# A change to a kernel

A Trainium2 kernel in raw Bass. Each change is traced through the code before it is run; then its result is given, and at the end why.

## The inputs

From the reference program:

~~~python
kernel_name = 'mk_seq_postln_d1_jaxref_r8_f17f9a'
_drawn_inputs = setup_inputs
def setup_inputs(seed: int=0):
    np.random.seed(seed)
    _w = jnp.asarray
    def _L0_attn_setup():
        import jax, jax.numpy as jnp
        import numpy as np
        H, KV, HD, HID = (32, 8, 128, 512)
        THETA, FACTOR, HI_FF, LO_FF, ORIG_MAX = (500000.0, 8.0, 4.0, 1.0, 1024)
        def _llama3_inv_freq():
            inv = 1.0 / THETA ** (np.arange(0, HD, 2, dtype=np.float64) / HD)
            wavelen = 2.0 * np.pi / inv
            low_wl = ORIG_MAX / LO_FF
            high_wl = ORIG_MAX / HI_FF
            smooth = (ORIG_MAX / wavelen - LO_FF) / (HI_FF - LO_FF)
            scaled = np.where(wavelen > low_wl, inv / FACTOR, inv)
            mid = (wavelen <= low_wl) & (wavelen >= high_wl)
            scaled = np.where(mid, (1 - smooth) * inv / FACTOR + smooth * inv, scaled)
            return scaled.astype(np.float32)
        def _rope_cos_sin(T):
            inv = _llama3_inv_freq()
            pos = np.arange(T, dtype=np.float32)
            freqs = pos[:, None] * inv[None, :]
            emb = np.concatenate([freqs, freqs], axis=-1)
            return (jnp.asarray(np.cos(emb)), jnp.asarray(np.sin(emb)))
        def _rotate_half(x):
            x1, x2 = jnp.split(x, 2, axis=-1)
            return jnp.concatenate([-x2, x1], axis=-1)
        key = jax.random.key(seed)
        ks = jax.random.split(key, 5)
        s = 1.0 / np.sqrt(HID)
        return {'x': jax.random.normal(ks[0], (1, 256, HID), jnp.float32), 'wq': jax.random.normal(ks[1], (HID, H * HD), jnp.float32) * s, 'wk': jax.random.normal(ks[2], (HID, KV * HD), jnp.float32) * s, 'wv': jax.random.normal(ks[3], (HID, KV * HD), jnp.float32) * s, 'wo': jax.random.normal(ks[4], (H * HD, HID), jnp.float32) * s}
    _L0_attn_in = _L0_attn_setup()
    def _L0_ffn_setup():
        import jax, jax.numpy as jnp
        import numpy as np
        RMS_EPS = 1e-05
        key = jax.random.key(seed)
        k1, k2, k3, k4 = jax.random.split(key, 4)
        B, S, H, I = (1, 256, 512, 1792)
        x = jax.random.normal(k1, (B, S, H), dtype=jnp.float32)
        ln_w = jnp.ones((H,), dtype=jnp.float32)
        gate_w = jax.random.normal(k2, (I, H), dtype=jnp.float32) * 0.02
        up_w = jax.random.normal(k3, (I, H), dtype=jnp.float32) * 0.02
        down_w = jax.random.normal(k4, (H, I), dtype=jnp.float32) * 0.02
        return {'x': x, 'ln_w': ln_w, 'gate_w': gate_w, 'up_w': up_w, 'down_w': down_w}
    _L0_ffn_in = _L0_ffn_setup()
    _d = {'L0_attn_x': _L0_attn_in['x'], 'L0_attn_wq': _L0_attn_in['wq'], 'L0_attn_wk': _L0_attn_in['wk'], 'L0_attn_wv': _L0_attn_in['wv'], 'L0_attn_wo': _L0_attn_in['wo'], 'L0_ffn_ln_w': _L0_ffn_in['ln_w'], 'L0_ffn_gate_w': _L0_ffn_in['gate_w'], 'L0_ffn_up_w': _L0_ffn_in['up_w'], 'L0_ffn_down_w': _L0_ffn_in['down_w']}
    _x0 = _d['L0_attn_x']
    _d['L0_attn_x'] = jax.random.normal(jax.random.fold_in(jax.random.key(seed), 1), (1, 1024, 512), dtype=_x0.dtype)
    del _x0
    return _d
def setup_inputs(seed=0):
    import zlib
    import numpy as np
    out = dict(_drawn_inputs(seed))
    spreads = {'L0_ffn_ln_w': (1.0, 0.2)}
    factors = {}
    for name, (base, spread) in spreads.items():
        noise = np.random.default_rng([zlib.crc32(name.encode()), seed]).standard_normal(out[name].shape)
        drawn = base * np.exp(spread * noise) if base else spread * noise
        out[name] = jnp.asarray(drawn.astype(out[name].dtype))
    for name, factor in factors.items():
        out[name] = (out[name] * factor).astype(out[name].dtype)
    return out
~~~

## The kernel

This version passes the check below. Parts that the changes do not touch are left out, as marked.

~~~python
from contextlib import ExitStack
import concourse.bass as bass
from concourse import mybir
F32 = mybir.dt.float32
F32R = mybir.dt.float32r
BF16 = mybir.dt.bfloat16
ALU = mybir.AluOpType
ACT = mybir.ActivationFunctionType
AX = mybir.AxisListType
P = 128
HEADS, KV_HEADS, HD = 32, 8, 128
T, HID, INTER = 1024, 512, 1792
REP = HEADS // KV_HEADS
NT = T // P
NC = HID // P
HALF = T // 2
HT = NT // 2
# ... lines 18 to 21 left out
SCALAR_TILES = NT - 1
WARM_UP = 9
MASKED = 3.0e38
QB = P // 4
PITCH = (3, 7)
UNITS = (13, 29)
SENT = ((0, 1), (2, 3), (4, 5), (6,), (7,))
ADDS_BEFORE = 2
KV_AT = {(1, 2): ("k", 0), (2, 2): ("k", 1), (3, 2): ("v", 0), (4, 2): ("v", 1)}
class Tally:
    PER = {
        "tile": REP * NT,
        "head": REP, "pt0": REP * 2, "pt1": REP * 3,
        "x": REP * 4 + 6,
        "ring": REP * 4 + 4,
        "copy": REP * 2 + 4,
        "split": REP * 2,
# ... lines 39 to 45 stand in the diff
        "wq": REP, "wo": REP, "wkv": 2,
        "stats": 0,
    }
    def __init__(self):
        self.n = dict.fromkeys(self.PER, 0)
        self.marks = {}
        self.group = 0
    def __getitem__(self, kind):
        return self.n[kind] + self.PER[kind] * self.group
    def at(self, kind, local):
        return local + self.PER[kind] * self.group
    def mark(self, name, kind):
        self.marks[name] = (kind, self.n[kind])
    def marked(self, name):
        return self.at(*self.marks[name])
    def add(self, kind, count=1):
        self.n[kind] += count
    def enter(self, group):
        self.group = group
    def leave(self, iterations):
        self.group = 0
        for kind, per in self.PER.items():
            self.n[kind] += per * (iterations - 1)
        for name, (kind, local) in self.marks.items():
            self.marks[name] = (kind, local + self.PER[kind] * (iterations - 1))
# ... lines 71 to 96 left out
def ropes_due(stage, j, i, last=False):
    def projected(ago):
        jj, ii = divmod(j * NT + i - ago, NT)
        return [unit for unit in (finished(jj, ii, last) if jj >= 0 else []) if unit[0] in "qk"]
    before = sum(len(projected(later)) for later in range(1, ROPE_STEPS[stage]))
    return [unit + (before, before + len(projected(0))) for unit in projected(ROPE_STEPS[stage])]
FIRST_HEAD = [(0, i) for i in range(NT)]
LOOP_STEPS = [(j, i) for j in range(1, REP + 1) for i in range(NT)]
LAST_STEPS = [(j, i) for j in range(1, REP - 2) for i in range(NT)]
LATE = [(2, 0), (2, 1), (2, 2), (2, 3), (2, 4), (2, 5), (3, 0), (3, 1), (3, 2), (3, 3), (2, 6), (2, 7),
        (3, 4), (3, 5), (3, 6), (3, 7)]
LATE_EXTRAS = {0: ("q", 0, 3, 0, NC), 3: ("pv", 1, 1, 0, HT), 4: ("pv", 1, 1, HT, NT), 5: ("q", 1, 3, 0, NC),
               7: ("pv", 0, 2, 0, HT), 13: ("pv", 0, 3, 0, HT)}
LATE_ROWS = {1: (1, (0, 1)), 2: (1, (2, 3)), 6: (1, (4, 5)), 7: (1, (6, 7)), 9: (2, (0, 1)), 10: (2, (2, 3)),
             14: (3, (0, 1, 2, 3))}
LATE_HIGH = {0: (3, 1), 1: (4, 1), 3: (0, 2), 5: (1, 2), 7: (2, 2), 9: (0, 3), 11: (1, 3), 12: (3, 2), 13: (4, 2)}
LATE_FIRST = (5, 11)
# ... lines 114 to 119 stand in the diff
    return [(kind, half, head)] if end == products(kind, half) else []
def score_chunks(i):
    width = P * (i + 1)
    if width <= 512:
        return [(0, 0, width)]
    return [(0, 0, width // 2), (512, width // 2, width // 2)]
def layer_kernel(nc, x, x_t, wq, wk, wv, wo, ln_w, gate_t, up_t, down_t, cos_t, sin_t, out):
    x_v = x.rearrange("b (i p) d -> p (b i) d", p=P)
    out_v = out.rearrange("b (i p) d -> p (b i) d", p=P)
    wq_v = wq.rearrange("(c p) n -> p c n", p=P)
    wk_v = wk.rearrange("(c p) n -> p c n", p=P)
    wv_v = wv.rearrange("(c p) n -> p c n", p=P)
    ln_w_v = ln_w.rearrange("(c p) -> p c", p=P)
    x_t_v = x_t.rearrange("(c p) t -> p c t", p=P)
    gate_v = gate_t.rearrange("(c p) i -> p c i", p=P)
    up_v = up_t.rearrange("(c p) i -> p c i", p=P)
    down_v = down_t.rearrange("(n p) k -> p n k", p=P)
    with ExitStack() as ctx:
        def sb(name, shape, dt=F32):
            return ctx.enter_context(nc.sbuf_tensor(name, [P] + shape, dt))
        def sem(name):
            return ctx.enter_context(nc.semaphore(name))
        y = sb("y", [NT, HID])
        xT_hi, xT_lo = sb("xT_hi", [NC, T], F32R), sb("xT_lo", [NC, T], F32R)
        PT_hi = [sb(f"PT_hi{h}", [4, UNITS[h] * QB], F32R) for h in range(2)]
        PT_lo = [sb(f"PT_lo{h}", [4, UNITS[h] * QB], F32R) for h in range(2)]
        turned = [sb(f"turned{h}", [4, UNITS[h] * QB]) for h in range(2)]
        Q_hi, Q_lo = sb("Q_hi", [T], F32R), sb("Q_lo", [T], F32R)
        K_hi, K_lo = sb("K_hi", [2, T], F32R), sb("K_lo", [2, T], F32R)
        V_hi, V_lo = sb("V_hi", [NT, HD], F32R), sb("V_lo", [NT, HD], F32R)
        O_hi, O_lo = sb("O_hi", [T], F32R), sb("O_lo", [T], F32R)
        V_stage = sb("V_stage", [T])
        cos_sin = sb("cos_sin", [2, T])
        cos_sb, sin_sb = cos_sin[:, 0], cos_sin[:, 1]
        wq_raw, wq_hi, wq_lo = sb("wq_raw", [NC, HD]), sb("wq_hi", [NC, HD], F32R), sb("wq_lo", [NC, HD], F32R)
        wkv_raw, wo_raw = sb("wkv_raw", [NC, HD]), sb("wo_raw", [NC, HD])
        wkv_hi, wkv_lo = sb("wkv_hi", [NC, HD], F32R), sb("wkv_lo", [NC, HD], F32R)
        wo_hi, wo_lo = sb("wo_hi", [2, HID], F32R), sb("wo_lo", [2, HID], F32R)
        probs = sb("probs", [2, T])
        qk_raw, rope_s = sb("qk_raw", [2, HALF]), sb("rope_s", [2, HALF])
        ident, mask = sb("ident", [P]), sb("mask", [T], BF16)
        neg_max = sb("neg_max", [4])
        row_sum, row_rcp = sb("row_sum", [2, NT]), sb("row_rcp", [2, NT])
# ... lines 163 to 168 stand in the diff
        table_scratch = sb("table_scratch", [1])
        def flat(tensor):
            dims = "abc"[:len(tensor.shape) - 1]
            return tensor[:] if len(dims) == 1 else tensor[:].rearrange(f"p {' '.join(dims)} -> p ({' '.join(dims)})")
        def part(tensor, at, shape):
            size = shape[0] * shape[1]
            return flat(tensor)[:, at:at + size].rearrange("p (a b) -> p a b", b=shape[1])
        gT = [[flat(a)[:, c * 2 * P:(c + 1) * 2 * P] for a in pair for c in range(2)]
              for pair in ((wq_hi, wkv_hi), (wq_lo, wkv_lo))]
        uT = [[flat(t[0])[:, c * 2 * P:(c + 1) * 2 * P] for c in range(NC)] for t in (PT_hi, PT_lo)]
        uT_flat = [flat(t[0])[:, 0:NC * 2 * P] for t in (PT_hi, PT_lo)]
        dT, last_dT = [[part(t, 0, (2, HID)) for t in pair] for pair in ((O_hi, O_lo), (Q_hi, Q_lo))]
        act = [part(t, 0, (2, T)) for t in (K_hi, K_lo)]
        gate_raw, up_raw = part(turned[0], 0, (NC, 2 * P)), part(cos_sin, 0, (NC, 2 * P))
        nx = [a[:, k] for a in (qk_raw, rope_s) for k in range(2)] + \
             [flat(turned[1])[:, k * HID:(k + 1) * HID] for k in (4, 5, 6)] + [sin_sb[:, 0:HID]]
# ... lines 185 to 198 left out
        sum_v, sum_w = qk_raw[:, 0], qk_raw[:, 1]
# ... lines 200 to 203 left out
        S = ctx.enter_context(nc.psum_tensor("S", [P, 2, T], F32))
        ACC = ctx.enter_context(nc.psum_tensor("ACC", [P, 4, HALF], F32))
        block_banks = [S[:, k // 2, (k % 2) * HALF:(k % 2 + 1) * HALF] for k in range(4)]
        xbank = [[S[:, c // 2, (c % 2) * HALF:(c % 2 + 1) * HALF] for c in range(NC)],
                 [ACC[:, c] for c in range(NC)]]
# ... lines 209 to 216 left out
                return units[:, :, at:at + (count - 1) * PITCH[half] + rows, :].rearrange("p a r i -> p a (r i)")
            whole = units[:, :, at:at + count * PITCH[half], :].rearrange("p a (u r) i -> p a u (r i)", u=count)
            return whole[:, :, :, 0:rows * QB]
        def sources(j):
            return late_PT if j == REP - 1 else (PT_hi, PT_lo)
        def by_query(tensor, half):
            return tensor[:, half * HALF:(half + 1) * HALF].rearrange("p (u a i) -> p a u i", u=HT, a=4)
        def by_block(bank):
            return ACC[:, bank].rearrange("p (a u i) -> p a u i", a=4, u=HT)
        x_in, x_t_in = sem("x_in"), [sem(f"x_t_in{part}") for part in range(len(X_PARTS))]
        table_in, ln_w_in = [sem(f"table_in{h}") for h in range(2)], sem("ln_w_in")
        wq_in, wkv_in, wo_in = sem("wq_in"), sem("wkv_in"), sem("wo_in")
        first_wk_in, first_wv_in = sem("first_wk_in"), sem("first_wv_in")
        gate_in, up_in, down_in = sem("gate_in"), sem("up_in"), sem("down_in")
        blocks_in = [sem(f"blocks_in{m}") for m in range(2)]
        block_sum_done = [sem(f"block_sum_done{m}") for m in range(2)]
# ... lines 233 to 238 stand in the diff
        x_sum_done, x_sum_hi_done = sem("x_sum_done"), sem("x_sum_hi_done")
        x_sum_lo_done = [sem(f"x_sum_lo_done{m}") for m in range(2)]
        block_done = sem("block_done")
        first_block_done = sem("first_block_done")
        mix_done = sem("mix_done")
        mult_done = sem("mult_done")
        const_done = sem("const_done")
        w_hi_done = sem("w_hi_done")
        wq_done, wkv_done, wo_done = sem("wq_done"), sem("wkv_done"), sem("wo_done")
        fw_hi_done, fw_lo_done = sem("fw_hi_done"), sem("fw_lo_done")
        xt_done, xt_hi_done, xt_lo_done = sem("xt_done"), sem("xt_hi_done"), sem("xt_lo_done")
        score_done = sem("score_done")
        max_done = sem("max_done")
        exp_done = sem("exp_done")
        turn_done = sem("turn_done")
        pt_in = [sem(f"pt_in{k}") for k in range(len(SENT))]
# ... lines 255 to 258 left out
        copy_done = sem("copy_done")
        split_hi_done = sem("split_hi_done")
        split_done = sem("split_done")
        y_done = sem("y_done")
        y_free = sem("y_free")
        rot_in = [sem("rot_in0"), sem("rot_in1")]
        product_done = sem("product_done")
        start_product_done = sem("start_product_done")
        rope_sum_done = sem("rope_sum_done")
        rope_hi_done = sem("rope_hi_done")
        rope_lo_done = sem("rope_lo_done")
# ... lines 270 to 288 left out
        def _(sp):
            sp.dma_start(wq_raw[:], wq_v[:, :, 0:HD]).then_inc(wq_in, 16)
            for arrived, (half, begin, end) in zip(x_t_in, X_PARTS):
                if (half, begin) == (1, 0):
                    sp.dma_start(wkv_raw[:], wk_v[:, :, 0:HD]).then_inc(first_wk_in, 16)
                    sp.dma_start(cos_sb[:, 0:HALF], cos_t[:, 0:HALF]).then_inc(table_in[0], 16)
# ... lines 295 to 306 left out
            def rotate():
                r, h = n.n["rope"] % 2, HD // 2
                n.add("copy")
                sp.wait_ge(copy_done, n["copy"])
                sp.dma_start(rope_s[0:h, r], qk_raw[h:P, r]).then_inc(rot_in[r], 16)
                sp.dma_start(rope_s[h:P, r], qk_raw[0:h, r]).then_inc(rot_in[r], 16)
                n.add("rope")
            def turn_over(k, dest=PT_lo):
                half, tiles = SENT[k][0] // HT, SENT[k]
                cols = slice(tiles[0] % HT * PITCH[half] * QB, (tiles[-1] % HT * PITCH[half] + tiles[-1] + 1) * QB)
                for a in range(4):
                    src = turned[half][a * QB:(a + 1) * QB, :, cols]
                    sp.dma_start(dest[half][:, a, cols].bitcast(F32), src).then_inc(pt_in[k], 16)
            def step(j, i, last=False):
# ... lines 321 to 325 left out
                for kind, _, _ in finished(j, i, last):
                    n.add("rope", kind in "qk")
# ... lines 328 to 330 left out
            for table, source in ((cos_sb, cos_t), (sin_sb, sin_t)):
                sp.dma_start(table[:, HALF:T], source[:, HALF:T]).then_inc(table_in[1], 16)
# ... lines 333 to 370 left out
            def late_step(s):
# ... lines 372 to 381 left out
                n.add("rope", s in (0, 5))
                if s == 12:
# ... lines 384 to 386 left out
                    sp.wait_ge(rope_sum_done, n["rope"])
# ... lines 388 to 390 left out
            def load_blocks(p, m):
                w_v, cols = (gate_v, up_v)[m], [bass.ds(p * 2 * P + i2 * P, P) for i2 in (1, 0)]
                flat_sums = block_sums[m].rearrange("p a b -> p (a b)")
                for k in range(2):
                    dst = flat_sums[:, k * NC * P:(k + 1) * NC * P].rearrange("p (c i) -> p c i", i=P)
                    sp.dma_start(dst, w_v[:, :, cols[k]]).then_inc(blocks_in[m], 16)
# ... lines 397 to 420 left out
        def _(pool):
# ... lines 422 to 430 left out
            for half, begin, end in ((0, 1, 3), (1, 5, 7)):
                nc.gpsimd.memset(turned[half][:, :, begin * QB:end * QB], 0.0).then_inc(const_done, 1)
            def split(kind, raw, hi, lo, done):
                pool.wait_ge(w_hi_done, n["wq"] + n["wo"] + n["wkv"] + 1)
                nc.gpsimd.tensor_tensor(lo, raw, hi.bitcast(F32), ALU.subtract).then_inc(done, 1)
                n.add(kind)
            def split_wq():
                split("wq", flat(wq_raw), flat(wq_hi), flat(wq_lo), wq_done)
            def split_wkv():
                split("wkv", flat(wkv_raw), flat(wkv_hi), flat(wkv_lo), wkv_done)
            def split_first_wv():
                split("wkv", flat(wo_raw), wo_hi[:, 1], wo_lo[:, 1], wkv_done)
            def split_wo():
                slot = n.n["wo"] % 2
                split("wo", flat(wo_raw), wo_hi[:, slot], wo_lo[:, slot], wo_done)
            def rope_sum(half, ago):
# ... lines 447 to 456 stand in the diff
                pool.wait_ge(rope_hi_done, n["rope"] - ago)
                nc.gpsimd.tensor_tensor(lo, qk_raw[:, r], hi.bitcast(F32), ALU.subtract).then_inc(rope_lo_done, 1)
            def k_half(a, slot, half):
                return a[:, bass.ds(slot, 1), half * HALF:(half + 1) * HALF].rearrange("p a b -> p (a b)")
            def qk_halves(kind, half, head, k_slot):
                if kind == "q":
                    return [a[:, half * HALF:(half + 1) * HALF] for a in (Q_hi, Q_lo)]
                return [k_half(a, k_slot, half) for a in (K_hi, K_lo)]
            def pt_low(k):
                half = SENT[k][0] // HT
                pool.wait_ge(pt_hi_done[half], n[f"pt{half}"] + (k - 1 if half else 1))
                lo, hi = of_tiles(PT_lo, SENT[k]), of_tiles(PT_hi, SENT[k])
                nc.gpsimd.tensor_tensor(lo, lo.bitcast(F32), hi.bitcast(F32), ALU.subtract).then_inc(pt_lo_done[half], 1)
                n.add(f"pt{half}", 3 * (k == 3) if half else 1)
            def step(j, i, k_slot, last=False):
                if i == 3:
# ... lines 473 to 487 left out
                for kind, half, head in finished(j, i, last):
                    n.add("rope", kind in "qk")
                    n.add("copy", kind in "qkv")
# ... lines 491 to 499 left out
            pool.wait_ge(rope_lo_done, 4)
            n.add("copy", len(START))
            n.add("rope", 4)
# ... lines 503 to 520 left out
            def late_step(s):
# ... lines 522 to 535 left out
                n.add("rope", s in (0, 5))
                n.add("copy", s in (0, 5))
            for s in range(len(LATE)):
                late_step(s)
            def act_low(u, unit_no):
# ... lines 541 to 543 left out
                nc.gpsimd.tensor_tensor(act[1][:, i2, cols], rope_s[:, u % 2], act[0][:, i2, cols].bitcast(F32),
# ... lines 545 to 551 left out
            def x_left(k):
                dst, (hi, lo) = (x_11, x_21)[k], [t[:, 2 * k:2 * k + 2] for t in new_x[0]]
                pool.wait_ge(xt_lo_done, 2 * NC + 2 * k + 2)
                nc.gpsimd.tensor_tensor(dst, hi.bitcast(F32), lo.bitcast(F32), ALU.add).then_inc(x_left_done, 1)
# ... lines 556 to 611 left out
        def _(act_e):
            n = Tally()
            def exponent(j, i):
# ... lines 615 to 619 left out
                src, dst = S[:, slot, 0:width], probs[:, slot, 0:width]
                if width > 512:
                    src = S[:, slot].rearrange("p (a b) -> p a b", a=2)[:, :, 0:width // 2]
                    dst = dst.rearrange("p (a b) -> p a b", a=2)
                nc.scalar.activation(dst, src, ACT.Exp, bias=neg_max[:, at:at + 1], scale=-1.0,
                                     accum_out=row_sum[:, j % 2, i:i + 1]).then_inc(exp_done, 1)
                n.add("tile")
            def pt_high(k, head, pt=(PT_hi, PT_lo)):
                act_e.wait_ge(pt_in[k], head * 64 + 64)
                nc.scalar.activation(of_tiles(pt[0], SENT[k]), of_tiles(pt[1], SENT[k]).bitcast(F32),
                                     ACT.Copy).then_inc(pt_hi_done[SENT[k][0] // HT], 1)
            def weight_hi(kind, hi, raw, arrived):
                act_e.wait_ge(arrived, (n[kind] - (2 if kind == "wkv" else 0)) * 16 + 16)
                nc.scalar.activation(hi, raw, ACT.Copy).then_inc(w_hi_done, 1)
                n.add(kind)
            def rope_high(hi, ago=0):
                act_e.wait_ge(rope_sum_done, n["rope"] - ago)
# ... lines 637 to 650 stand in the diff
                n.add("copy")
# ... lines 652 to 659 stand in the diff
                    dst, src = by_query(O_hi, half), by_block(n.n["ring"] % 2 * 2)
                    n.add("ring")
                else:
                    dst, src = V_hi[:, half * HT:(half + 1) * HT, :].rearrange("p a b -> p (a b)"), ACC[:, 1 + half * 2]
                nc.scalar.activation(dst, src, ACT.Copy).then_inc(split_hi_done, 1)
                n.add("x")
            def step(j, i, k_slot, last=False):
                if i == HIGH_AT[1][0]:
                    pt_high(1, n["head"])
                exponent(j + (i + 1) // NT, (i + 1) % NT)
                if i == 2:
                    weight_hi("wo", wo_hi[:, n.n["wo"] % 2], flat(wo_raw), wo_in)
                for k, (step_of, ago) in enumerate(HIGH_AT):
                    if i == step_of and j >= ago and k != 1:
                        pt_high(k, n["head"] - ago)
                for kind, half, head in finished(j, i, last):
                    if kind in "qkv":
# ... lines 677 to 683 left out
                if any(kind in "qk" for kind, _, _ in finished(j, i, last)):
# ... lines 685 to 704 left out
            def start_high(u):
                kind, half = START[u]
                cols = slice(half * HALF, (half + 1) * HALF)
                act_e.wait_ge(rope_sum_done, u + 1)
# ... lines 709 to 751 left out
            def late_step(s):
# ... lines 753 to 762 left out
                for kind, half, head in late_finished(s):
# ... lines 764 to 766 left out
                    elif s != 13:
# ... lines 768 to 784 left out
            def silu(p, u):
                act_e.wait_ge(gu_done, p * 4 + (u + 1))
                nc.scalar.activation(qk_raw[:, u % 2], S[:, u % 2, 0:HALF], ACT.Silu).then_inc(silu_done, 1)
            def act_high(p, u):
# ... lines 789 to 791 left out
                nc.scalar.activation(act[0][:, i2, cols], rope_s[:, u % 2], ACT.Copy).then_inc(act_hi_done, 1)
            def blocks_high(p, m, first=False):
# ... lines 794 to 798 left out
                for dst, raw in ((block_a[m][0], block_sums[m][:, 1:4]), (block_s[m][0], block_sums[m][:, 4:8])):
                    nc.scalar.activation(dst.rearrange("p a b -> p (a b)"), raw.rearrange("p a b -> p (a b)"),
# ... lines 801 to 901 left out
        def _(dve):
            n = Tally()
            def maximum(i):
# ... lines 905 to 908 left out
                src = S[:, slot, 0:width]
                if width > 512:
                    src = S[:, slot].rearrange("p (a b) -> p a b", a=2)[:, :, 0:width // 2]
# ... lines 912 to 914 left out
                nc.vector.tensor_tensor_reduce(src, src, bias, scale=1.0, scalar=MASKED, op0=ALU.add, op1=ALU.min,
                                               accum_out=neg_max[:, at:at + 1]).then_inc(max_done, 1)
                n.add("tile")
            def turn(i, tile, sent=()):
# ... lines 919 to 922 left out
                dst = turned[half][:, :, u * PITCH[half] * QB:(u * PITCH[half] + i + 1) * QB]
                src = probs[:, tile % 2, 0:(i + 1) * P]
                nc.vector.transpose(dst.rearrange("p b (r i) -> p r b i", i=QB),
                                    src.rearrange("p (r b i) -> p r b i", b=4, i=QB)).then_inc(turn_done, 1)
# ... lines 927 to 931 left out
            def start_low(k):
                dve.wait_ge(rope_hi_done, k + 1)
                kind, half = START[k]
                cols = slice(half * HALF, (half + 1) * HALF)
                hi, lo = [a[:, cols] for a in (Q_hi, Q_lo)] if kind == "q" else [a[:, 0, cols] for a in (K_hi, K_lo)]
                nc.vector.tensor_tensor(lo, start_c[:, k % 2], hi.bitcast(F32), ALU.subtract).then_inc(rope_lo_done, 1)
            def start_cos(k):
                half, r = START[k][1], k % 2
                dve.wait_ge(copy_done, k + 1)
                if k >= 2:
                    dve.wait_ge(rope_lo_done, k - 1)
                nc.vector.tensor_tensor(start_c[:, r], qk_raw[:, r], cos_sb[:, half * HALF:(half + 1) * HALF],
                                        ALU.mult).then_inc(start_product_done, 1)
            def start_sum(k):
                half, r = START[k][1], k % 2
                dve.wait_ge(rot_in[r], (k // 2 + 1) * 32)
                nc.vector.tensor_tensor(rope_s[:, r], rope_s[:, r], sin_sb[:, half * HALF:(half + 1) * HALF],
                                        ALU.mult).then_inc(start_product_done, 1)
                dve.wait_ge(start_product_done, 2 * k + 2)
                nc.vector.tensor_tensor(start_c[:, r], start_c[:, r], rope_s[:, r], ALU.add).then_inc(rope_sum_done, 1)
            def split_low(kind, half, head):
                dve.wait_ge(split_hi_done, n["split"] + n["turned_v"] + 1)
                if kind == "vt":
                    hi, lo = [a[:, half * HT:(half + 1) * HT, :].rearrange("p a b -> p (a b)") for a in (V_hi, V_lo)]
                    nc.vector.tensor_tensor(lo, ACC[:, 1 + half * 2], hi.bitcast(F32), ALU.subtract).then_inc(y_free, 1)
                    n.add("turned_v")
                    n.add("y")
                    return
                hi, lo = [by_query(a, half) for a in (O_hi, O_lo)]
                nc.vector.tensor_tensor(lo, by_block(n.n["ring"] % 2 * 2), hi.bitcast(F32),
                                        ALU.subtract).then_inc(split_done, 1)
# ... lines 963 to 968 stand in the diff
                n.add("recip")
            def add_rows(t, head):
                dve.wait_ge(y_done, n["y"] + 1)
                dve.wait_ge(rcp_done, n["recip"])
                nc.vector.scalar_tensor_tensor(out=y[:, t, :], in0=ACC[:, 1 + n.n["y"] % 2 * 2],
                                               scalar=row_rcp[:, head % 2, t:t + 1], in1=y[:, t, :],
                                               op0=ALU.mult, op1=ALU.add).then_inc(y_free, 1)
                n.add("y")
            def splits(j, i, last=False):
# ... lines 978 to 985 stand in the diff
                turn(i, tile)
                splits(*((j, i - 1) if i else (j - 1, NT - 1)), last)
                for k in LOW_AT.get(i, ()) if j > 0 else ():
                    pt_low(k)
                for t in row_tiles(j, i):
                    add_rows(t, j - 1)
            nc.vector.memset(eps_ln[:], LN_EPS).then_inc(eps_done, 1)
            dve.wait_ge(w_hi_done, 1)
            nc.vector.tensor_tensor(wq_lo[:], wq_raw[:], wq_hi[:].bitcast(F32), ALU.subtract).then_inc(wq_done, 1)
            nc.vector.memset(eps_rms[:], RMS_EPS * LN_EPS).then_inc(y_free, ADDS_BEFORE)
            def xT_raw_low(half, begin, end):
                for c in range(begin, end):
                    dve.wait_ge(xt_hi_done, half * NC + c + 1)
                    cols = slice(half * HALF, (half + 1) * HALF)
                    nc.vector.tensor_tensor(xT_lo[:, c, cols], xT_raw[:, c, cols], xT_hi[:, c, cols].bitcast(F32),
                                            ALU.subtract).then_inc(xt_lo_done, 1)
            xT_raw_low(0, 0, NC)
            dve.wait_ge(w_hi_done, 2)
            nc.vector.tensor_tensor(wkv_lo[:], wkv_raw[:], wkv_hi[:].bitcast(F32), ALU.subtract).then_inc(wkv_done, 1)
            dve.wait_ge(const_done, 7)
            dve.wait_ge(table_in[0], 32)
            start_cos(0)
            xT_raw_low(1, 0, NC)
            start_sum(0)
            start_cos(1)
            start_low(0)
            start_sum(1)
            dve.wait_ge(table_in[1], 32)
            start_cos(2)
            start_low(1)
            start_sum(2)
# ... lines 1017 to 1022 stand in the diff
                    start_low(2)
                    start_sum(3)
                if i == 1:
                    start_low(3)
            dve.wait_ge(x_in, 16 * HT)
            with dve.Fori(0, GROUPS - 1) as g:
                n.enter(g)
                for j, i in LOOP_STEPS:
                    step(j, i)
            n.leave(GROUPS - 1)
            for j, i in LAST_STEPS:
                step(j, i, last=True)
            def statistics(t, rows_done):
                dve.wait_ge(y_free, rows_done + ADDS_BEFORE)
                nc.vector.bn_stats(stats[:, t, :], y[:, t, :]).then_inc(stats_done, 1)
            def late_splits(s):
                for kind, half, head in late_finished(s - 1) if s else finished(1, NT - 1, True):
# ... lines 1040 to 1046 stand in the diff
                    late_splits(s)
                if s + 1 < len(LATE):
                    maximum(LATE[s + 1][1])
                if s + 1 == len(LATE):
                    return
                if s != 14:
                    turn(LATE[s][1], tile, {6: (0,), 8: (1,), 12: (2,)}.get(s, ()))
                if s not in (8, 14):
                    late_splits(s)
                if s in (0, 2):
                    pt_low(2 if s == 0 else 4)
                j, ts = LATE_ROWS.get(s, (0, ()))
                for t in ts:
                    add_rows(t, j)
                    if t in (1, 2) and j == REP - 1:
                        turn(NT - 3 + t, n.n["tile"] - 3 + t, (2 + t,))
                    if j == REP - 1 and t:
# ... lines 1064 to 1066 left out
            def product(p, u, first=False):
# ... lines 1068 to 1070 left out
                nc.vector.tensor_tensor(rope_s[:, u % 2], S[:, u % 2, HALF:2 * HALF], qk_raw[:, u % 2],
                                        ALU.mult).then_inc(prod_done, 1)
            def down_add(p, t):
                dve.wait_ge(y_done, p * NT + (y_base + t + 1))
                nc.vector.tensor_tensor(y[:, t, :], ACC[:, t % HT], y[:, t, :], ALU.add).then_inc(y_free, 1)
# ... lines 1076 to 1087 left out
            def act_product(p, k, mixed):
                dve.wait_ge(mix_done, p * 14 + (mixed - 7))
                dve.wait_ge(silu_done, p * 4 + {2: 1, 3: 2, 0: 3, 1: 4}[k])
                nc.vector.tensor_tensor(ups[k], ups[k], gates[k], ALU.mult).then_inc(mult_done, 1)
            def mixes(p, m, first=False):
                done = p * 14 + (7 * m - 14)
                bank, dst = block_banks, (gates, ups)[m]
# ... lines 1095 to 1098 left out
                nc.vector.tensor_tensor(sum_v, bank[1], sum_a, ALU.add).then_inc(mix_done, 1)
                dve.wait_ge(block_done, done + 3)
                dve.wait_ge(mix_done, done + 1)
                nc.vector.tensor_tensor(sum_w, bank[2], sum_v, ALU.add).then_inc(mix_done, 1)
                if m == 1:
                    dve.wait_ge(act_lo_done, p * 4)
                elif not first:
# ... lines 1106 to 1108 left out
                nc.vector.scalar_tensor_tensor(out=dst[2], in0=bank[3], scalar=-1.0, in1=sum_w, op0=ALU.mult,
                                               op1=ALU.add).then_inc(mix_done, 1)
                dve.wait_ge(block_done, done + 5)
                nc.vector.tensor_tensor(dst[3], bank[0], sum_w, ALU.add).then_inc(mix_done, 1)
                nc.vector.tensor_tensor(sum_v, bank[0], sum_v, ALU.add).then_inc(mix_done, 1)
# ... lines 1114 to 1116 left out
                nc.vector.tensor_tensor(dst[0], bank[1], sum_a, ALU.add).then_inc(mix_done, 1)
# ... lines 1118 to 1121 left out
                nc.vector.tensor_tensor(dst[1], bank[2], sum_v, ALU.add).then_inc(mix_done, 1)
# ... lines 1123 to 1153 left out
            def norm(dst, t, row):
                return nc.vector.tensor_scalar(dst, y[:, t, :], mean_var[:, t, 0:1], inv_spread[:, row, t:t + 1],
                                               ALU.subtract, ALU.mult)
# ... lines 1157 to 1160 left out
            def new_x_low(half):
                for c in range(NC):
                    dve.wait_ge(xt_hi_done, (2 + half) * NC + c + 1)
                    hi, lo = [t[:, c] for t in new_x[half]]
                    nc.vector.scalar_tensor_tensor(out=lo, in0=xbank[half][c], scalar=ln_w_sb[:, c:c + 1],
                                                   in1=hi.bitcast(F32), op0=ALU.mult, op1=ALU.subtract).then_inc(xt_lo_done, 1)
# ... lines 1167 to 1195 left out
            product(0, 0, first=True)
# ... lines 1197 to 1199 left out
            product(0, 1, first=True)
# ... lines 1201 to 1209 left out
            product(0, 2, first=True)
# ... lines 1211 to 1213 left out
            product(0, 3, first=True)
# ... lines 1215 to 1236 left out
            def finish(t):
                dve.wait_ge(inv_done, 3 + t)
                if t < SCALAR_TILES:
                    nc.vector.scalar_tensor_tensor(out=shift[:, t:t + 1], in0=mean_var[:, t, 0:1], scalar=-1.0,
                                                   in1=inv_spread[:, 0, t:t + 1], op0=ALU.mult, op1=ALU.mult).then_inc(shift_done, 1)
# ... lines 1242 to 1258 left out
        def _(pe):
            n = Tally()
            def product(dst, a, b, start, stop):
                nc.tensor.matmul(dst, a[0], b[0], start=start, stop=False)
                nc.tensor.matmul(dst, a[0], b[1], start=False, stop=False)
                return nc.tensor.matmul(dst, a[1], b[0], start=False, stop=stop)
            def scores(j, i, k_slot, queries=None):
                slot = n.n["tile"] % 2
                if i % HT == 0:
                    pe.wait_ge(rope_lo_done, n.marked(("q", i // HT)))
                if n.n["tile"] >= 2:
                    pe.wait_ge(exp_done, n["tile"] - 1)
                q = queries or [a[:, i * P:(i + 1) * P] for a in (Q_hi, Q_lo)]
                for col, key, width in score_chunks(i):
                    dst = S[:, slot, col:col + width]
                    k = [a[:, bass.ds(k_slot, 1), key:key + width].rearrange("p a b -> p (a b)") for a in (K_hi, K_lo)]
                    nc.tensor.matmul(dst, q[0], k[0], start=True, stop=False)
                    nc.tensor.matmul(dst, q[0], k[1], start=False, stop=False)
                    last = nc.tensor.matmul(dst, q[1], k[0], start=False, stop=True)
                last.then_inc(score_done, 1)
                n.add("tile")
            def other(kind, half, head, begin, end, start=False, late=None):
                bank = 1 + half * 2 if kind == "vt" else n.n["ring"] % 2 * 2
                acc, count = ACC[:, bank], products(kind, half)
                if kind == "vt":
# ... lines 1284 to 1290 stand in the diff
                    else:
                        pe.wait_ge(wkv_done, n["wkv"] + 1)
                for k in range(begin, end):
                    if start and kind == "q":
                        pe.wait_ge(xt_lo_done, half * NC + k + 1)
                    if kind in "qkv":
                        w = (wq_hi, wq_lo) if kind == "q" else (wkv_hi, wkv_lo)
                        if start and kind == "v":
                            w = [a[:, 1].rearrange("p (c n) -> p c n", n=HD) for a in (wo_hi, wo_lo)]
                        cols = slice(half * HALF, (half + 1) * HALF)
                        last = product(acc, [a[:, k, :] for a in w], [a[:, k, cols] for a in (xT_hi, xT_lo)],
                                       k == 0, k == count - 1)
                    if kind == "vt":
                        key = (half * HT + k) * P
                        last = nc.tensor.transpose(acc[:, k * P:(k + 1) * P], V_stage[:, key:key + P], ident[:])
                        if k == HT - 2:
                            last.then_inc(y_done, 1)
                    if kind == "pv":
                        if k == 0 and half == 0 and head % REP == 0:
                            pe.wait_ge(y_free, n.marked(("vt", 1)) + ADDS_BEFORE)
                        first = max(0, k - HT * half)
                        if k == 0 and late is not None and half == 1:
                            pe.wait_ge(late_lo_done[late - 2], 3)
                        elif k == 0:
                            pe.wait_ge(pt_lo_done[half], (n[f"pv{half}"] + 1) * (2 + half))
                        pts = [of_tiles(pt, range(half * HT + first, half * HT + HT), k)
                               for pt in ((PT_hi, PT_lo) if late is None else sources(late))]
                        last = product(acc.rearrange("p (a u i) -> p a u i", a=4, i=QB)[:, :, first:, :],
                                       [v[:, k, :] for v in (V_hi, V_lo)], pts, k == 0, k == count - 1)
                if end < count:
                    return
                last.then_inc(x_done, 1)
                n.add("x")
                if kind == "vt":
                    n.add("y")
                    n.mark((kind, half), "y")
                    return
                n.add("ring")
# ... lines 1329 to 1334 stand in the diff
                    n.add(f"pv{half}")
                if kind in "qk":
                    n.add("rope")
                    n.mark((kind, half), "rope")
                if half == 1 and kind in "qkv":
                    n.add("wq" if kind == "q" else "wkv")
            def rows(t, ahead=0):
                if t % HT == 0:
                    pe.wait_ge(split_done, n.marked(("pv", t // HT)))
                pe.wait_ge(wo_done, n["wo"] + (1 + ahead))
                pe.wait_ge(y_free, n["y"] + (ADDS_BEFORE - 1))
                cols, slot = slice(t * P, (t + 1) * P), (n.n["wo"] + ahead) % 2
                o, w = (O_hi[:, cols], O_lo[:, cols]), (wo_hi[:, slot], wo_lo[:, slot])
                product(ACC[:, 1 + n.n["y"] % 2 * 2], o, w, True, True).then_inc(y_done, 1)
                n.add("y")
                n.add("wo", t == NT - 1)
            def step(j, i, slots, last=False):
# ... lines 1352 to 1366 left out
            for _ in range(WARM_UP):
                nc.tensor.matmul(ACC[:, 1, 0:P], ident[:], ident[:], start=True, stop=True).then_inc(warm_done, 1)
            pe.wait_ge(warm_done, WARM_UP)
            for u, (kind, half) in enumerate(START):
                other(kind, half, 0, 0, NC, start=True)
                if kind == "k":
                    n.mark(("q", half), "rope")
# ... lines 1374 to 1397 left out
            def gate_up(p, u, first=False):
# ... lines 1399 to 1402 left out
                for bank, w in enumerate((gT, uT)):
                    if u == 0:
                        pe.wait_ge(fw_lo_done, 2 + bank)
                    for c in range(NC):
                        if first and (u, bank, c) == (0, 1, 0):
                            for t in range(HT, NT):
                                rows(t)
                        if first and (u, bank, c) == (1, 1, 0):
                            pe.wait_ge(y_free, y_base + ADDS_BEFORE)
                            transpose_rows(1)
                        if first and u % 2 == 0 and bank == 0:
                            pe.wait_ge(xt_lo_done, (2 + half) * NC + c + 1)
                        last = product(S[:, u % 2, bank * HALF:(bank + 1) * HALF], [a[c][:, w_cols] for a in w],
                                       [a[:, c] for a in new_x[half]], c == 0, c == NC - 1)
                last.then_inc(gu_done, 1)
            def down(p, t, w):
# ... lines 1419 to 1422 left out
                for i2 in range(2):
                    last = product(ACC[:, t % HT], [a[:, i2, cols] for a in act], [a[:, i2, :] for a in w],
                                   i2 == 0, i2 == 1)
                last.then_inc(y_done, 1)
            def blocks(p, m, first=False):
# ... lines 1428 to 1432 left out
                def one(bank, a, b):
                    for c in range(2):
                        last = product(block_banks[bank], [t[:, c] for t in a], [t[:, c] for t in b], c == 0, c == 1)
# ... lines 1436 to 1528 left out
        args.append(nc.dram_tensor(name, a.shape, mybir.dt.from_np(a.dtype), kind="ExternalInput").ap())
# ... lines 1530 to 1533 left out
~~~

## The check

Each version is built for the chip and then run in the instruction-level simulator with its race detector on. The run must end, and the outputs must be finite and agree with the reference within bounds. A version can fail by a data race, a semaphore race, a deadlock, NaN or inf, wrong values, a read of memory that it has not written, or a refusal by the build. The simulator fills memory that was never written with NaN and refuses most reads of bytes that still belong to an earlier tile. The race detector takes semaphore waits and drains, with what follows from them, as order. Queue order serves between TensorE's matmuls and transposes, except in the row-tile case below; on another engine it does not order a compute instruction's write after an earlier compute instruction's read, whatever the distance. It also counts as data races, when nothing orders them, two engines on one PSUM bank and 32-partition quadrant, reads included; two matmuls from different row tiles of one tiling mode into one bank and quadrant; and two Pool instructions in which different Q7 cores both read or both write the same 16 partitions, the cores being counted from each operand's start partition. A wait on an engine's compute instruction covers its earlier compute instructions. Most reads of SBUF or PSUM bytes last written under another tensor's name are refused, padding included.

## Change 1, to the kernel above

~~~diff
--- before.py
+++ after.py
@@ -39,7 +39,7 @@
         "y": REP * NT + 2,
         "rope": REP * 2 + 2,
         "rot0": REP + 1, "rot1": REP + 1,
-        "product": REP * 4 + 4,
+        "product": REP * 2 + 2,
         "recip": REP * 2,
         "turned_v": 2,
         "pv0": REP, "pv1": REP,
@@ -114,6 +114,7 @@
 X_ALL = HEADS * 4 + GROUPS * 6
 X_PARTS = [(0, 0, 1), (0, 1, 2), (0, 2, NC), (1, 0, 2), (1, 2, NC)]
 START = [("q", 0), ("k", 0), ("q", 1), ("k", 1), ("v", 0)]
+START_ROPES = 4
 V_FIRST = {0: ("v", 1)}
 def late_finished(s):
     kind, half, head, _, end = LATE_EXTRAS.get(s, (None, 0, 0, 0, -1))
@@ -163,6 +164,7 @@
         ln_w_sb = sb("ln_w_sb", [NC])
         stats, mean_var = sb("stats", [NT, 6]), sb("mean_var", [NT, 2])
         shift = sb("shift", [NT])
+        rope_raw = sb("rope_raw", [HALF])
         spread, inv_spread = sb("spread", [2, NT]), sb("inv_spread", [2, NT])
         zero = sb("zero", [1])
         eps_ln, eps_rms = sb("eps_ln", [1]), sb("eps_rms", [1])
@@ -233,6 +235,7 @@
         block_hi_done = [sem(f"block_hi_done{m}") for m in range(2)]
         block_lo_done = [sem(f"block_lo_done{m}") for m in range(2)]
         late_lo_done = [sem("late_lo_done0"), sem("late_lo_done1")]
+        cos_done = sem("cos_done")
         down_hi_done, down_lo_done = sem("down_hi_done"), sem("down_lo_done")
         x_left_done = sem("x_left_done")
         x_right_done = sem("x_right_done")
@@ -447,10 +450,10 @@
                 r, cols = (n.n["rope"] - 1 - ago) % 2, slice(half * HALF, (half + 1) * HALF)
                 n.add(f"rot{r}")
                 pool.wait_ge(rot_in[r], n[f"rot{r}"] * 32)
-                nc.gpsimd.tensor_tensor(qk_raw[:, r], qk_raw[:, r], cos_sb[:, cols], ALU.mult).then_inc(product_done, 1)
                 nc.gpsimd.tensor_tensor(rope_s[:, r], rope_s[:, r], sin_sb[:, cols], ALU.mult).then_inc(product_done, 1)
-                n.add("product", 2)
+                n.add("product")
                 pool.wait_ge(product_done, n["product"])
+                pool.wait_ge(cos_done, n["rope"] - ago - START_ROPES)
                 nc.gpsimd.tensor_tensor(qk_raw[:, r], qk_raw[:, r], rope_s[:, r], ALU.add).then_inc(rope_sum_done, 1)
             def rope_low(hi, lo, ago=0):
                 r = (n.n["rope"] - 1 - ago) % 2
@@ -637,14 +640,19 @@
                 nc.scalar.activation(hi, qk_raw[:, (n.n["rope"] - 1 - ago) % 2], ACT.Copy).then_inc(rope_hi_done, 1)
             def copy_out(kind, half, start=False):
                 act_e.wait_ge(x_done, n["x"] + 1)
-                dst, src = qk_raw[:, n.n["rope"] % 2], ACC[:, n.n["ring"] % 2 * 2]
+                dst, src = qk_raw[:, n.n["rope"] % 2] if start else rope_raw[:], ACC[:, n.n["ring"] % 2 * 2]
                 if kind == "v":
                     dst = V_stage[:, half * HALF:(half + 1) * HALF].rearrange("p (k i b) -> p k b i", k=HT, b=4)
                     src = src.rearrange("p (k b i) -> p k b i", k=HT, b=4)
                 if kind in "qk" and n.n["rope"] >= 2:
-                    act_e.wait_ge(rope_sum_done if start else rope_lo_done, n["rope"] - 1)
+                    act_e.wait_ge(rope_sum_done, n["rope"] - 1)
+                if kind in "qk" and not start:
+                    r = (n.n["rope"] - 1) % 2
+                    act_e.wait_ge(rot_in[r], n[f"rot{r}"] * 32)
                 nc.scalar.activation(dst, src, ACT.Copy,
                                      scale=-1.0 if kind == "q" else 1.0).then_inc(copy_done, 1)
+                if kind in "qk":
+                    n.add("rot%d" % (n.n["rope"] % 2))
                 n.add("rope", kind in "qk")
                 n.add("x")
                 n.add("ring")
@@ -652,8 +660,8 @@
             def rotate():
                 r, h = (n.n["rope"] - 1) % 2, HD // 2
                 act_e.wait_ge(copy_done, n["copy"])
-                nc.scalar.dma_start(rope_s[0:h, r], qk_raw[h:P, r]).then_inc(rot_in[r], 16)
-                nc.scalar.dma_start(rope_s[h:P, r], qk_raw[0:h, r]).then_inc(rot_in[r], 16)
+                nc.scalar.dma_start(rope_s[0:h, r], rope_raw[h:P]).then_inc(rot_in[r], 16)
+                nc.scalar.dma_start(rope_s[h:P, r], rope_raw[0:h]).then_inc(rot_in[r], 16)
             def split_high(kind, half):
                 act_e.wait_ge(x_done, n["x"] + 1)
                 if kind == "pv":
@@ -963,6 +971,17 @@
                 n.add("ring")
                 n.add("split")
                 reciprocals(head, half)
+            def cos_product(kind, half):
+                n.add("rope")
+                n.add("copy")
+                r = (n.n["rope"] - 1) % 2
+                dve.wait_ge(copy_done, n["copy"])
+                dve.wait_ge(rope_lo_done, n["rope"] - 2)
+                nc.vector.scalar_tensor_tensor(out=qk_raw[:, r], in0=ACC[:, n.n["ring"] % 2 * 2],
+                                               scalar=-1.0 if kind == "q" else 1.0,
+                                               in1=cos_sb[:, half * HALF:(half + 1) * HALF],
+                                               op0=ALU.mult, op1=ALU.mult).then_inc(cos_done, 1)
+                n.add("ring")
             def reciprocals(head, half):
                 rows = slice(half * HT, (half + 1) * HT)
                 nc.vector.reciprocal(row_rcp[:, head % 2, rows], row_sum[:, head % 2, rows]).then_inc(rcp_done, 1)
@@ -978,8 +997,11 @@
                 for kind, half, head in finished(j, i, last) if j >= 0 else ():
                     if kind in ("pv", "vt"):
                         split_low(kind, half, head)
+                    elif kind in "qk":
+                        cos_product(kind, half)
                     else:
                         n.add("ring")
+                        n.add("copy")
             def step(j, i, last=False):
                 tile = n.n["tile"] - 1
                 maximum((i + 1) % NT)
@@ -1017,6 +1039,8 @@
             maximum(0)
             start_cos(3)
             n.add("ring", len(START))
+            n.add("copy", len(START))
+            n.add("rope", START_ROPES)
             for j, i in FIRST_HEAD:
                 step(j, i)
                 if i == 0:
@@ -1040,7 +1064,7 @@
                     if kind == "pv":
                         split_low(kind, half, head)
                     else:
-                        n.add("ring")
+                        cos_product(kind, half)
             def late_step(s):
                 tile = n.n["tile"] - 1
                 if s in (8, 14):
@@ -1284,7 +1308,9 @@
                     pe.wait_ge(copy_done, n.marked(("v", half)))
                     pe.wait_ge(y_free, n["y"] + (ADDS_BEFORE - 1))
                 elif begin == 0 and ("bank", bank) in n.marks:
-                    pe.wait_ge(copy_done if n.marks["bank", bank][0] == "copy" else split_done, n.marked(("bank", bank)))
+                    source = n.marks["bank", bank][0]
+                    pe.wait_ge({"copy": copy_done, "rope": cos_done, "split": split_done}[source],
+                               n.marked(("bank", bank)) - (START_ROPES if source == "rope" else 0))
                 if begin == 0 and kind in "qkv":
                     if kind == "q":
                         pe.wait_ge(wq_done, n["wq"] + 1)
@@ -1329,6 +1355,8 @@
                 released = "copy" if kind in "qkv" else "split"
                 n.add(released)
                 n.mark(("bank", bank), released)
+                if kind in "qk" and n.n["rope"] >= START_ROPES:
+                    n.marks["bank", bank] = ("rope", n.n["rope"] + 1)
                 if kind in ("pv", "v"):
                     n.mark((kind, half), released)
                 if kind == "pv":
~~~

### Trace

1. The hunks in order.
- `Tally.PER["product"]` drops from 20 to 10 per group.
- `START_ROPES = 4` is added.
- `rope_raw`, [128, 512] fp32, is allocated: one slot of 2048 bytes.
- Semaphore `cos_done` is added.
- Pool `rope_sum` loses the cosine product, counts one product, and waits on `cos_done`.
- ACT `copy_out` writes `rope_raw` outside the start, waits on `rope_sum_done` and `rot_in`, and counts `rot0`/`rot1`.
- ACT `rotate` reads `rope_raw`.
- DVE gains `cos_product`, which reads ACC bank 0 or 2 and writes `qk_raw[:, r]`. `splits` and `late_splits` call it, and DVE starts with `copy` 5 and `rope` 4.
- PE releases a q/k bank on `cos_done`.

2. Does the new tensor fit? Bytes per partition:
- y 16384, xT 32768, PT and turned 3 x 21504 = 64512, Q 8192, K 16384, V 8192: 146432.
- O 8192, V_stage 4096, cos_sin 8192, wq trio 6144, raw pair 4096, wkv pair 4096, wo pair 8192: 189440.
- probs 8192, qk_raw and rope_s 8192, ident and mask 2560, small tensors about 600: about 208980.

With 2048 more the sum is about 211030. The Trainium skill's SBUF page gives 224 KiB less 16 KiB of descriptor scratch, or about 208 KiB. About 1,800 bytes remain, so every visible allocation fits. Lines 185-198 and 200-203 are left out and might hold another one.

3. Is `cos_product` legal? `in0` is fp32 PSUM, `in1` is `cos_sb` in SBUF and the output is SBUF fp32. There is one PSUM input, which the PSUM page allows. Every operand starts at partition 0. The scale, -1 for q and 1 for k, matches `copy_out`, so both rotary halves keep one sign.

4. Do the DVE counts match? START holds four ropes and one v: copy 5, rope 4, ring 5. `finished(0, 0)` gives `("v", 1)`, handled at DVE step (0,1) by `n.add("ring")` and `n.add("copy")`: copy 6, ring 6. The next rope, index m = 4, makes copy 7, and `dve.wait_ge(copy_done, n["copy"])` is the seventh ACT copy. Its bank is `6 % 2 * 2` = 0, read before `n.add("ring")`. Per group there are 8 q, 2 k and 2 v, so copy is 12 = REP*2+4. Ring, with 8 pv, is 20, and rope is 10. The even totals keep slot parity across trips. In LATE the extras are only q and pv, so `cos_product` in its else branch is right for s = 0 and 5.

5. Is `cos_done` counted alike at both waits? Pool handles rope index `n["rope"] - 1 - ago`. Its position among non-start ropes is that index minus 3, which equals `n["rope"] - ago - START_ROPES`. For m = 4 both give 1. On PE the mark is set before `n.add("rope")`, so it stores m + 1 = 5; less 4, the wait is again 1. In group g both add 10g, as does the DVE count. START ropes 0..3 fail `n.n["rope"] >= START_ROPES` and keep their `copy` mark, which suits them because nothing but ACT reads those banks.

6. Can two engines meet on the ACC bank? PE fills it and increments `x_done`. ACT copies, and `copy_done` fires on completion. DVE waits for that copy and then reads. The next PE `other` on that bank waits for `cos_done`. The three accesses form a chain. The `vt` and row work uses banks 1 and 3.

7. Does a mark carried into the traced loop name the right kind? The loop is traced once, with the mark left by FIRST_HEAD, and must also suit the end of j = 4. A q mark becomes `("rope", ...)` and advances by 10 per group, as does `cos_done`. The list of extras that fixes which kind ends each head is left out, so whether a v could stand where FIRST_HEAD leaves a q is not visible.

8. May `qk_raw[:, r]` be overwritten? `cos_product` of rope m waits for `rope_lo_done >= n["rope"] - 2`, which is m - 1, so the low split of rope m - 2 is done. That split waited for `rope_hi_done`, so the ACT read is done too. For m = 4 the value is 3: `start_low(2)` is finished, and its chain includes `start_sum(2)`, which waited for the SP rotation DMA out of `qk_raw`. DVE issues `start_low(2)` after step (0,0), ahead of any `cos_product`.

9. Is `rope_raw` reused too soon? `copy_out` of rope m waits on `rot_in[(m-1) % 2]` at 32 times its count. At m = 4 that is `rot_in[1] >= 64`, from START. At m = 5 it is `rot_in[0] >= 96`, both DMAs of rope 4. Each is the full count for both half-transfers; the DMA page warns that only the full count means data has landed. No later pair on that semaphore is issued before the wait, so a mixed count cannot meet it. Counting starts inside `copy_out`, START included, so each parity is at 2 at m = 4.

10. Does the looser ACT wait expose `rope_s[:, r]`? The rotation DMA follows `copy_done`, and that copy waited for `rope_sum_done >= m - 1`, meaning the sum of rope m - 2, its last reader, is done. The former `rope_lo_done` wait guarded `qk_raw`, which ACT no longer writes here; DVE holds that guard now.

11. Who else depended on the removed Pool product? `up_raw` overlays `cos_sin`. SP waits on `rope_sum_done` at s = 12, and each sum now waits for `cos_done`, so the DVE read of `cos_sb` is covered. DVE itself waited for `table_in[0]` and `table_in[1]` before the first head. The `product_done` target falls to one per rope with its increments.

12. Can waits close a circle? DVE reaches rope m one step after PE finishes it, behind `maximum((i + 1) % NT)` and `turn`, where `split_low` already stands. The low split of m - 2 used to gate the ACT copy of m, earlier in the same chain, so Pool necessarily has it before the sum of m. PE reuses a bank only after the other ring bank: q at late step 0, pv at 3, q at 5. The cosine of step 0 runs at DVE step 1. The order of scores and extras inside PE `step` is left out; the visible spacing shows no cycle.

13. Weighing: the riskiest new access is the DVE read of the ACC bank after ACT's read. It is closed by `dve.wait_ge(copy_done, n["copy"])` on one side and PE's `cos_done` entry on the other. Remaining doubt lies in the unseen schedule of extras and the narrow space margin. The forecast is a pass.

Verdict before the run: it passes the check (chance of passing: 82 in 100).

### Result

The version passed the check. It also gave the right result on a Trainium2 chip.

## Why change 1 passed

A near version failed with a data race:

~~~text
PsumBankConflict: PSUM bank conflict (core 0): PE WRITE(ACC) and the earlier DVE READ(ACC) both use PSUM bank 6, partitions 0-31, and nothing orders them: the earlier instruction is DVE instruction #55 and engine PE is only synchronized with DVE instructions through #53.
[cut]
~~~

From that version to this one:

~~~diff
--- before.py
+++ after.py
@@ -1356,5 +1356,5 @@
                 n.add(released)
                 n.mark(("bank", bank), released)
-                if kind in "qk" and not start:
+                if kind in "qk" and n.n["rope"] >= START_ROPES:
                     n.marks["bank", bank] = ("rope", n.n["rope"] + 1)
                 if kind in ("pv", "v"):
~~~

The weakest place is the reuse of an ACC ring bank. The change gives a q/k bank a second reader: `cos_product` on DVE reads ACC after ACT's copy, so `copy_done` no longer means the bank is free. PE must wait for `cos_done`, and the mark line selects that: `n.marks["bank", bank] = ("rope", n.n["rope"] + 1)`.

The near version differs only in its guard, `not start`. Its message names a PE write and an earlier DVE read of ACC in bank 6, likely `ACC[:, 2]` behind S's four banks, with nothing ordering them. For the five START calls both guards agree: those q/k ropes have counts 0..3. They can differ only where a later q/k call passes a true `start`, likely in the first head; that call is not printed. Such a bank kept its `copy` mark, and PE could write it while DVE was still reading.

The count guard `n.n["rope"] >= START_ROPES` marks every rope from index 4 on, exactly those that get a `cos_product`. For index 4 the wait is 5 - 4 = 1, the first `cos_done`.

The rule is in the message and the PSUM page: two engines on one bank and quadrant must be ordered.

The trace in hindsight. The forecast was right. Steps 5 and 6 decided it: 5 closes the guard on START ropes by the count, 6 the chain ACT copy, DVE read, PE write. Recounted, step 2's listed tensors give 208976 bytes, 211024 with `rope_raw`, under about 212,800.

Steps 2, 7 and 12 left doubts on unprinted lines: other allocations, the kind that ends each head, the order inside PE `step`. The build and the simulator pass settle space and deadlock for this program, and show no unordered access there; the chip run gave the right values. Step 4's placing of `("v", 1)` also rests on the body of `finished`, which is left out.

To carry over. When a second engine starts reading a PSUM bank, check that every reuse waits on that engine's semaphore or on one that is raised only after that read, and that the guard choosing the wait selects exactly the calls for which the new read is issued, not a flag that may be passed for another purpose.
